# A change to a kernel

A Trainium2 kernel in raw Bass. Each change is traced through the code before it is run; then its result is given, and at the end why.

## The inputs

From the reference program:

~~~python
kernel_name = 'mk_xattn_ffn_d2_seqx_r4_e7d21c'
~~~

The reference program's inputs, by name, type and shape:

~~~text
x: float32 [4, 1024, 256]
ctx_1024: float32 [4, 154, 256]
mask_Bx1x1xS2_ik0: int32 [4, 1, 1, 154]
L0_xattn_W: float32 [256, 512]
L0_xattn_b: float32 [256]
L0_ffn_Wg: float32 [8, 256]
L0_ffn_W1: float32 [8, 512, 256]
L0_ffn_W2: float32 [8, 256, 512]
L0_ffn_W3: float32 [8, 512, 256]
L1_xattn_W_out: float32 [256, 256]
L1_ffn_w_gate: float32 [768, 256]
L1_ffn_w_up: float32 [768, 256]
L1_ffn_w_down: float32 [256, 768]
~~~

## The kernel

This version passes the check below. Parts that the changes do not touch are left out, as marked.

~~~python
from contextlib import ExitStack
import numpy as np
import concourse.bass as bass
from concourse import mybir
# ... lines 5 to 10 stand in the diff
U16 = mybir.dt.uint16
ALU = mybir.AluOpType
ACT = mybir.ActivationFunctionType
AX = mybir.AxisListType
P = 128
B, L, D = 4, 1024, 256
N = B * L
NT = N // P
BT = L // P
DC = D // P
S2 = 154
SR = S2 - P
E, CAP, H = 8, 512, 512
HC = H // P
CT = CAP // P
SEG = P // E
ROW = D + E
HEADS, HD = 16, 16
HI = 768
HIC = HI // P
DIGITS = 15
QB = 32
EPS = 1e-5
STEP = 4
NS = NT // STEP
PAIRS = HIC // 2
FT = NS * PAIRS
TB = STEP * P
FW = 2 * TB
UP = (NS - 1, NS - 2) + tuple(range(NS - 2))
KEPT = NS - 2
SPILL = 6
DOWN = (5, 7, 6, 2, 3, 4, 0, 1)
# ... lines 44 to 53 stand in the diff
    expert, pair = p % E, 4 * (p // E % 4) + p // 32
    same = expert[:, None] == expert[None, :]
    c[:, C_ID:C_ID + P] = np.eye(P)
# ... lines 57 to 68 stand in the diff
    kx = np.zeros((B, 2, 64, HEADS // 2, S2), np.float32)
    kT = heads.reshape(B, S2, HEADS // 2, 2, HD).transpose(0, 3, 4, 2, 1)
# ... lines 71 to 90 left out
class Chain:
    def __init__(self, eng, sem):
        self.eng, self.sem, self.n = eng, sem, 0
    def step(self, ins):
        ins.then_inc(self.sem, 1)
        self.n += 1
    def wait(self):
        self.eng.wait_ge(self.sem, self.n)
    def link(self, ins):
        self.step(ins)
        self.wait()
# ... lines 102 to 162 left out
    for _ in range(3):
# ... lines 164 to 166 left out
def build(nc, a, out):
    with ExitStack() as ctx:
        def sem(name):
            return ctx.enter_context(nc.semaphore(name))
        def sb(stack, name, shape, dt=F32):
            return stack.enter_context(nc.sbuf_tensor(name, shape, dt))
        bank = [ctx.enter_context(nc.psum_tensor(f"bank{i}", [P, 1024], F32)) for i in range(4)]
# ... lines 174 to 177 left out
        row_dram = nc.dram_tensor("row_dram", (N, ROW), F32, kind="Internal").ap()
        def tiles(dram):
            return dram.rearrange("(t p) d -> p t d", p=P)
        cst = sb(ctx, "cst", [P, C_END])
        ident = cst[:, C_ID:C_ID + P]
        ones = cst[:, C_ONE:C_ONE + P]
        stats = sb(ctx, "stats", [P, NT, 6])
        mean = sb(ctx, "mean", [P, NT])
        rstd = sb(ctx, "rstd", [P, NT])
# ... lines 187 to 189 left out
        idx = sb(ctx, "idx", [P, E, CT], U32)
# ... lines 191 to 198 left out
        PR, G, GH, MW, SW = HEADS // 2, 4, 4, 32, 64
# ... lines 200 to 219 left out
        def key_heads(act, raw, K, Kr, b, h):
            rows = slice(h * SW, (h + 1) * SW)
            act.wait_ge(k_in, 32 * (b + 1))
            act.activation(K[rows, :, h, :], raw[0][rows, :, 0:P], ACT.Copy, scale=any16[rows, b:b + 1]).then_inc(k_hi, 1)
            for o in range(2):
                act.activation(key_tail(Kr, rows, h, o), raw_tail(raw[0], rows, o), ACT.Copy, scale=any16[rows, b:b + 1]).then_inc(k_hi, 1)
        def key_remainders(dve, raw, K, Kr, b, h):
            rows = slice(h * SW + 32, h * SW + 48)
            dve.wait_ge(k_hi, NKH * b + 3 * h + 3)
            dve.scalar_tensor_tensor(K[rows, :, h, :], raw[0][rows, :, 0:P], any16[rows, b:b + 1], K[rows, :, h, :].bitcast(F32),
                                     ALU.mult, ALU.subtract).then_inc(k_lo, 1)
            for o in range(2):
# ... lines 232 to 243 stand in the diff
            wgT = sb(st, "wgT", [P, DC, E])
            wx1T, wx2T = sb(st, "wx1T", [P, DC, D]), sb(st, "wx2T", [P, DC, D])
# ... lines 246 to 252 stand in the diff
            raw0 = sb(st, "kraw0", [P, PR, S2]), sb(st, "kbraw0", [P, G, S2])
            mrow, mcol = sb(st, "mrow", [P, B, S2], I32), sb(st, "mcol", [P, B, 2], I32)
            va, anyv, anyb = sb(st, "va", [P, B, S2]), sb(st, "anyv", [P, B]), sb(st, "anyb", [P, B])
# ... lines 256 to 262 left out
            id_in, w1_in, ctx0_in, ctx_in, w2_in, rest_in = (sem(n + "_in") for n in "id w1 ctx0 ctx w2 rest".split())
# ... lines 264 to 270 left out
            with nc.Block() as block:
                @block.sync
                def _(sp):
# ... lines 274 to 300 left out
                    stored(0)
                    turned_rows(6)
# ... lines 303 to 311 stand in the diff
                    act.dma_start(wgT[:], a["wgT"].rearrange("(c p) e -> p c e", p=P)).then_inc(w1_in, 16)
                    act.dma_start(ctxT[:, 0], a["ctxT"][:, 0]).then_inc(ctx0_in, 16)
                    act.dma_start(wx2T[:], a["wx2T"].rearrange("(c p) e -> p c e", p=P)).then_inc(w2_in, 16)
                    act.dma_start(b_bc[:], a["b"].rearrange("(o d) -> o d", o=1).broadcast_to([P, D])).then_inc(w2_in, 16)
                    act.dma_start(xT[0][:], a["xT"][0]).then_inc(xT_in[0], 16)
# ... lines 317 to 349 left out
                def _(dve):
# ... lines 351 to 490 left out
                def _(pool):
                    for t in (K0, Kr0, Kb0):
                        pool.memset(t[:].bitcast(F32) if t.dtype == F32R else t[:], 0.0).then_inc(k_set, 1)
                    def biased_rows(t0, t1):
                        b = t0 // BT
                        pool.wait_ge(s_bias, b + 1)
                        pool.tensor_tensor(x1[:, t0:t1, :], xr[:, t0:t1, :], bias[:, b:b + 1, :].broadcast_to([P, t1 - t0, D]),
                                           ALU.add).then_inc(s_xb, 1)
                    pool.wait_ge(x_in[0], 16)
                    biased_rows(0, UT)
                    biased_rows(UT, STEP)
                    for s in range(1, NS):
                        if s % 2:
                            pool.wait_ge(s_x1, UT * 2 * (s - 1) + 1)
                        pool.wait_ge(x_in[part_of(s)], 16)
                        biased_rows(s * STEP, (s + 1) * STEP)
                    pool.wait_ge(s_xb, NS + 1)
                    pool.wait_ge(g_mask, 12)
                    masked_keys(pool, raw0, Kb0, 0)
                @block.tensor
                def _(pe):
# ... lines 512 to 572 left out
                    for k in range(2):
                        mm = pe.transpose(bank[2][:, k * P:(k + 1) * P], rx[:, k, :], ident)
                    mm.then_inc(s_sums, 1)
        NW = 2 * HIC * D + DC * HI
# ... lines 577 to 589 stand in the diff
                                        bass.IndirectOffsetOnAxis(ap=idx[:, e, k:k + 1], axis=0)).then_inc(e_got[e % 2], 16)
        def expert_weights(eng, e, i):
            for m, name in enumerate(("w1T", "w3T", "w2T")):
# ... lines 593 to 599 stand in the diff
            thr = sb(st, "thr", [P, 1], I32)
            cnt3 = sb(st, "cnt3", [P, 3])
            got = sb(st, "got", [P, 3])
            v, ex = sb(st, "v", [P, 2 * P]), sb(st, "ex", [P, 2 * P])
            junk = sb(st, "junk", [P, 2 * P])
            gt, eq, cgt, ceq = (sb(st, n, [P, 2 * P]) for n in ("gt", "eq", "cgt", "ceq"))
            slot, wt, wn16 = sb(st, "slot", [P, 2 * P]), sb(st, "wt", [P, 2 * P]), sb(st, "wn16", [P, 2 * P])
            pick = sb(st, "pick", [P, 2 * P])
# ... lines 608 to 831 stand in the diff
            QN = QT * P
            NQ = N // QN
# ... lines 834 to 837 left out
            def place(at, n):
# ... lines 839 to 892 left out
            TURN = {use: (n % 2, n // 2) for n, use in enumerate(TB_USES)}
# ... lines 894 to 897 left out
            S_ = [bank[2][:, i * QN:(i + 1) * QN] for i in range(2)]
# ... lines 899 to 927 left out
                def split(s):
                    pool.wait_ge(q_q, s * QT + QT)
                    if s:
                        wait_full(pool, "qt", s - 1, QT - 1)
                    pool.tensor_copy(qx[:, :, :, 0:HD], q[:]).then_inc(q_qx, 1)
                    pool.tensor_copy(qx[:, :, :, 2 * HD:3 * HD], q[:]).then_inc(q_qx, 1)
                    pool.wait_ge(q_qx, s * 3 + 1)
                    pool.tensor_tensor(qx[:, :, :, HD:2 * HD], q[:], qx[:, :, :, 0:HD].bitcast(F32), ALU.subtract).then_inc(q_qx, 1)
# ... lines 936 to 1311 left out
            top, top_gq, top_sq = sb(fs, "top", [P, 2]), sb(fs, "top_gq", [P, 1], I16), sb(fs, "top_sq", [P, 1], U16)
            sb(fs, "place0", [P, 4])
            with ExitStack() as first:
                uwh, uwl = (sb(first, f"uw{part}", [P, DC * HI], F32R) for part in "hl")
                ux = [sb(first, f"ux{i}", [P, 2, FW], F32R) for i in range(2)]
                low = sb(first, "low", [P, 6, FW])
# ... lines 1318 to 1320 left out
                high = sb(first, "high", [P, 16, FW])
# ... lines 1322 to 1324 left out
            oh, ol = ([sb(fs, f"o{part}{i}", [P, FW], F32R) for i in range(3)] for part in "hl")
# ... lines 1326 to 1344 left out
            PK_G, PK_U, PK_P = NS, NS + 2 * FT, NS + 3 * FT + 1
            PK_O = NS + 4 * FT + 2
# ... lines 1347 to 1624 left out
            def ffn_tensor(pe):
# ... lines 1626 to 1670 left out
                for t in range(FT):
# ... lines 1672 to 1675 left out
                    def part(o, ws, k):
# ... lines 1677 to 1697 left out
            with nc.Block() as block:
                @block.sync
                def _(sp):
# ... lines 1701 to 1706 stand in the diff
                            weights(n * 2 + i, i)
                    attention_sync(sp)
                    ffn_sync(sp)
                @block.gpsimd
                def _(pool):
                    def gathered(e):
                        if e >= 2:
                            pool.wait_ge(e_xT, e + 1)
                            pool.wait_ge(e_yw, e * CT + CT)
                        gather(pool, e, xg[e % 2])
                    def scattered(e):
                        pool.wait_ge(e_yw, e * CT + 3 * CT)
                        for k in range(CT):
                            pool.indirect_dma_start(x2_dram, bass.IndirectOffsetOnAxis(ap=idx[:, e, k:k + 1], axis=0),
# ... lines 1721 to 1726 stand in the diff
                        if e + 2 < E:
                            gathered(e + 2)
                        scattered(e)
                    attention_gpsimd(pool)
                    ffn_gpsimd(pool)
                @block.vector
                def _(dve):
                    def weights_lo(e, i, m):
                        dve.wait_ge(e_wh, e * 3 + m + 1)
                        dve.tensor_tensor(wl[i][:, m, :], w[i][:, m, :], wh[i][:, m, :].bitcast(F32), ALU.subtract).then_inc(e_wl, 1)
# ... lines 1737 to 1758 left out
                    def expert(e, i, more):
# ... lines 1760 to 1774 left out
                        dve.wait_ge(e_y, e + 3)
                        dve.wait_ge(e_free, e + 1)
                        dve.sem_inc(e_turn, 1)
# ... lines 1778 to 1790 stand in the diff
                    chained(dve, E, expert)
                    attention_vector(dve)
                    ffn_vector(dve)
                @block.scalar
                def _(act):
                    def weights_hi(e, i, m):
                        act.wait_ge(e_w[i], e * 24 + (48 - 24 * i))
                        act.wait_ge(e_y, e + 1)
                        act.copy(wh[i][:, m, :], w[i][:, m, :]).then_inc(e_wh, 1)
# ... lines 1800 to 1806 left out
                    def gates(e, i, more):
                        for c in range(HC):
                            act.wait_ge(e_h, e * HC + c + 1)
                            act.wait_ge(e_hT, e * HC + c + 1)
                            act.activation(gate[c % 2][:], bank[1][:, (c % 2) * CAP:(c % 2 + 1) * CAP],
                                           ACT.Silu).then_inc(e_gate, 1)
                            if more and c < 3:
                                weights_hi(e + 1, 1 - i, c)
# ... lines 1815 to 1830 stand in the diff
                        pe.wait_ge(e_got[i], e * (8 * CT) + (16 * CT - 8 * CT * i))
                        pe.wait_ge(e_xl, e + 1)
                        for c in range(DC):
                            for k in range(CT):
                                mm = pe.transpose(bank[0][:, c * CAP + k * P:c * CAP + (k + 1) * P],
                                                  xg[i][:, k, c * P:(c + 1) * P], ident)
                        mm.then_inc(e_xT, 1)
# ... lines 1838 to 1865 left out
def kernel(x, ctx_1024, mask_Bx1x1xS2_ik0, L0_xattn_W, L0_xattn_b, L0_ffn_Wg, L0_ffn_W1, L0_ffn_W2, L0_ffn_W3,
# ... lines 1867 to 1871 left out
    cst, grid = constants()
# ... lines 1873 to 1893 left out
~~~

## The check

Each version is built for the chip and then run in the instruction-level simulator with its race detector on. The run must end, and the outputs must be finite and agree with the reference within bounds. A version can fail by a data race, a semaphore race, a deadlock, NaN or inf, wrong values, a read of memory that it has not written, or a refusal by the build. The simulator fills memory that was never written with NaN and refuses most reads of bytes that still belong to an earlier tile.

## Change 1, to the kernel above

~~~diff
--- before.py
+++ after.py
@@ -5,6 +5,7 @@
 F32 = mybir.dt.float32
 F32R = mybir.dt.float32r
 BF16 = mybir.dt.bfloat16
+F16 = mybir.dt.float16
 I32 = mybir.dt.int32
 U32 = mybir.dt.uint32
 I16 = mybir.dt.int16
@@ -44,10 +45,10 @@
 QMAX = 32767.0
 C_ID, C_ONE, C_BLK, C_TRI = 0, P, 2 * P, 3 * P
 C_IND = 4 * P
-C_BITS = C_IND + E
-C_ROW = C_BITS + 31
-C_TILE = C_ROW + 1
-C_END = C_TILE + 2 * P
+C_END = C_IND + E
+G_TOKEN = 3 * DIGITS + 1
+G_PLACE = G_TOKEN + 2 * P
+G_END = G_PLACE + P
 def constants():
     p = np.arange(P)
     c = np.zeros((P, C_END), np.float32)
@@ -57,12 +58,12 @@
     c[:, C_BLK:C_BLK + P] = same
     c[:, C_TRI:C_TRI + P] = same & (pair[:, None] < pair[None, :])
     c[:, C_IND:C_IND + E] = expert[:, None] == np.arange(E)
-    c[:, C_BITS:C_BITS + 31] = 2.0 ** np.arange(30, -1, -1)
-    c[:, C_ROW] = p
-    c[:, C_TILE:C_TILE + 2 * P] = (2 * pair + np.arange(2)[:, None]).reshape(-1, 4).T.reshape(-1)
     c[:, C_ONE:C_ONE + P] = 1.0
     digit = (np.arange(1, 4) << (29 - 2 * np.arange(DIGITS)[:, None])).reshape(-1)
-    grid = np.broadcast_to(np.append(digit, 1).astype(np.float32), (P, 3 * DIGITS + 1)).copy()
+    grid = np.zeros((P, G_END), np.float32)
+    grid[:, 0:G_TOKEN] = np.append(digit, 1)
+    grid[:, G_TOKEN:G_PLACE] = (2 * pair + np.arange(2)[:, None]).reshape(-1) * P + p[:, None] - N // 2
+    grid[:, G_PLACE:G_END] = np.arange(P) // 4
     return c, grid
 def attention_layouts(ctx, mask):
     heads = ctx.reshape(B, S2, HEADS, HD)
@@ -232,12 +233,17 @@
                 dve.scalar_tensor_tensor(key_tail(Kr, rows, h, o), raw_tail(raw[0], rows, o), any16[rows, b:b + 1],
                                          key_tail(Kr, rows, h, o).bitcast(F32), ALU.mult, ALU.subtract).then_inc(k_lo, 1)
         x1 = sb(resid, "x1", [P, NT, D])
+        WE = DC * H
+        e0 = ctx.enter_context(ExitStack())
+        wh0, wl0 = sb(e0, "wh0", [P, 3, WE], F32R), sb(e0, "wl0", [P, 3, WE], F32R)
+        xg1 = sb(e0, "xg1", [P, CT, ROW])
         l0 = ctx.enter_context(ExitStack())
         UT = 2
         NU = NT // UT
         xn = [sb(l0, f"xn{i}", [P, STEP, D]) for i in range(2)]
         sg = sb(l0, "sg", [P, 2 * P])
         shift = sb(l0, "shift", [P, NT])
+        grid = sb(l0, "grid", [P, G_END])
         x1_out = sem("x1_out")
         with ExitStack() as st:
             RING = 4
@@ -246,7 +252,7 @@
             wgz = sb(st, "wgz", [P, DC, 56])
             b_bc, bias = sb(st, "b_bc", [P, D]), sb(st, "bias", [P, B, D])
             ctxT, csum = sb(st, "ctxT", [P, B, DC, S2]), sb(st, "csum", [P, B, DC])
-            summed = sb(st, "summed", [P, B, DC, S2])
+            summed = wh0[:].rearrange("p m w -> p (m w)")[:, 0:B * DC * S2].rearrange("p (b c s) -> p b c s", b=B, c=DC)
             xT = [sb(st, f"xT{i}", [P, STEP, DC, P]) for i in range(RING)]
             x1T = [sb(st, f"x1T{i}", [P, STEP, DC, P]) for i in range(RING)]
             rx, raw_sg = sb(st, "rx", [P, 2, P]), sb(st, "raw_sg", [P, 2 * P])
@@ -303,9 +309,10 @@
                     turned_rows(7)
                     stored(1)
                     sp.dma_start(cst[:, 2 * P:C_END], a["cst"][:, 2 * P:C_END]).then_inc(rest_in, 16)
+                    sp.dma_start(grid[:], a["grid"]).then_inc(rest_in, 16)
                     stored(2)
                     stored(3)
-                    sp.wait_ge(rest_in, 16)
+                    sp.wait_ge(rest_in, 32)
                 @block.scalar
                 def _(act):
                     act.dma_start(wx1T[:], a["wx1T"].rearrange("(c p) e -> p c e", p=P)).then_inc(w1_in, 16)
@@ -577,13 +584,14 @@
         wn = x1[:].rearrange("p t d -> p (t d)")[:, 0:NW]
         wblk = wn.rearrange("p (n q) -> p n q", q=QB)
         f_w, f_dve = sem("f_w"), sem("f_dve")
-        WE = DC * H
         flat = xr[:].rearrange("p t d -> p (t d)")
         w = [flat[:, i * 3 * WE:(i + 1) * 3 * WE].rearrange("p (m w) -> p m w", m=3) for i in range(2)]
         h = flat[:, 6 * WE:6 * WE + HC * CAP].rearrange("p (c t) -> p c t", c=HC)
         e_w = [sem(f"e_w{i}") for i in range(2)]
         xg0 = wupT[:].rearrange("p c n -> p (c n)")[:, 0:CT * ROW].rearrange("p (k r) -> p k r", k=CT)
         e_got = [sem(f"e_got{i}") for i in range(2)]
+        e_xT, e_xh, e_xl, e_h, e_gate, e_hT, e_hh, e_hl, e_y, e_yw, e_put, e_wh, e_wl = (
+            sem("e_" + n) for n in "xT xh xl h gate hT hh hl y yw put wh wl".split())
         def gather(pool, e, dst):
             for k in range(CT):
                 pool.indirect_dma_start(dst[:, k, :], None, row_dram,
@@ -593,7 +601,6 @@
                 eng.dma_start(w[i][:, m, :].rearrange("p (c h) -> p c h", c=HC if m == 2 else DC),
                               a[name][bass.ds(e, 1)].rearrange("o (c p) h -> p (o c) h", p=P)).then_inc(e_w[i], 16)
         with ExitStack() as st:
-            grid = sb(st, "grid", [P, 3 * DIGITS + 1])
             above = [sb(st, f"above{j}", [P, 2 * P]) for j in range(3)]
             cand, tail = sb(st, "cand", [P, 3], I32), sb(st, "tail", [P, 3], I32)
             base = sb(st, "base", [P, 2, 3])
@@ -608,224 +615,227 @@
             small, found = sb(st, "small", [P, 32]), sb(st, "found", [P, 2])
             sums, prior = sb(st, "sums", [P, 2]), sb(st, "prior", [P, 4])
             emax = sb(st, "emax", [1, E])
-            slotT = sb(st, "slotT", [P, 2 * P], I32)
-            hi, lo = sb(st, "hi", [P, 2 * P], I32), sb(st, "lo", [P, 2 * P], I32)
-            hi16, lo16, tile16 = (sb(st, n, [P, 2 * P], BF16) for n in ("hi16", "lo16", "tile16"))
-            hot_hi = sb(st, "hot_hi", [P, 32, 2 * P], BF16)
-            hot = sb(st, "hot", [P, 16, 2 * P], BF16)
-            hot_lo = sb(st, "hot_lo", [P, 2, 16, 2 * P], BF16)
+            CELLS, CHUNK = 2 * P // 4, 16
+            hi, lo = sb(st, "hi", [P, CELLS, 4], I16), sb(st, "lo", [P, CELLS, 4], I16)
+            token = sb(st, "token", [P, CELLS, 4], F16)
+            high_mark, low_mark = sb(st, "high_mark", [P, 32, 4], I16), sb(st, "low_mark", [P, 16, 4], I16)
+            hot_hi = sb(st, "hot_hi", [P, CELLS, 32, 4], F16)
+            hot = sb(st, "hot", [P, CELLS, 16, 4], F16)
+            hot_id = sb(st, "hot_id", [P, CELLS, 16, 4], F16)
             wT = sb(st, "wT", [P, NT, E])
-            first_row, ids = sb(st, "first_row", [P, 2, 16, 4]), sb(st, "ids", [P, 2, 16, 4])
+            ids = sb(st, "ids", [P, 2, 16, 4])
             half, cnt0, want, cnt, rowmax, negmax, star, need, sume, rsum, bits, gone, before = (small[:, i:i + 1] for i in range(13))
-            d_dve, d_cnt, d_pe, d_act, d_bits, d_out = (sem(n) for n in ("d_dve", "d_cnt", "d_pe", "d_act", "d_bits", "d_out"))
-            d_tot, d_mid, d_row, d_sum, d_hot = (sem("d_" + n) for n in "tot mid row sum hot".split())
+            d_dve, d_cnt, d_pe, d_act, d_out = (sem(n) for n in ("d_dve", "d_cnt", "d_pe", "d_act", "d_out"))
+            d_tot, d_mid, d_row, d_sum, d_hot, d_place = (sem("d_" + n) for n in "tot mid row sum hot place".split())
             d_put = [sem(f"d_put{i}") for i in range(2)]
             UNIT = [float(1 << max(29 - 2 * n, 0)) for n in range(DIGITS + 1)]
             HIGH = 12
             onesw = ones[:, 0:1].broadcast_to([P, 2 * P])
-            TOK = bank[3][:, 512:512 + 2 * P].rearrange("p (q n l e) -> p q n l e", q=2, n=2, e=4)
+            TOK = bank[3][:, 512:512 + P].rearrange("p (q l e) -> p q l e", q=2, e=4)
+            WARM = 12
             MAXES, MAXROW, PRIOR, SLOTS, EXPS, WTS, IDS, SPREAD = range(1, 9)
-            with nc.Block() as block:
-                @block.sync
-                def _(sp):
-                    sp.dma_start(grid[:], a["grid"]).then_inc(d_bits, 16)
-                    for i in range(2):
-                        expert_weights(sp, i, i)
-                    for s in range(NS):
-                        sp.wait_ge(d_row, s * STEP + STEP)
-                        sp.dma_start(tiles(row_dram)[:, s * STEP:(s + 1) * STEP, 0:D], xn[s % 2][:]).then_inc(d_put[s % 2], 16)
-                    sp.wait_ge(x1_out, 16 * B)
-                    at = 0
-                    for name, n, cols in (("w_up", HIC, D), ("w_gate", HIC, D), ("w_down", DC, HI)):
-                        sp.dma_start(wn[:, at:at + n * cols].rearrange("p (n w) -> p n w", n=n),
-                                      a[name].rearrange("(n p) w -> p n w", p=P)).then_inc(f_w, 16)
-                        at += n * cols
-                    sp.wait_ge(d_act, 4)
-                    sp.dma_start(tiles(row_dram)[:, :, D:ROW], wT[:]).then_inc(d_out, 16)
-                @block.vector
-                def _(dve):
-                    ch, tot = Chain(dve, d_dve), Chain(dve, d_tot)
-                    dve.tensor_scalar(junk[:], sg[:], 0.0, 0.0, ALU.is_ge, ALU.add, accum_out=cnt0).then_inc(d_cnt, 1)
-                    dve.tensor_reduce(rowmax, sg[:], AX.X, ALU.max).then_inc(d_mid, 1)
-                    dve.wait_ge(d_pe, 1)
-                    ch.link(dve.tensor_scalar(half, bank[1][:, 0:1], CAP - 0.5, 0.5, ALU.is_ge, ALU.subtract))
-                    ch.step(dve.tensor_scalar(v[:], sg[:], half, 2.0, ALU.mult, ALU.mult))
-                    ch.step(dve.tensor_scalar(want, half, float(2 * CAP - N - 1), 0.5 * (N + 1), ALU.mult, ALU.add))
-                    dve.wait_ge(d_bits, 16)
-                    tot.step(dve.tensor_copy(cand[:], grid[:, 0:3]))
-                    ch.step(dve.memset(found[:], 0.0))
-                    ch.step(dve.tensor_copy(tile16[:], cst[:, C_TILE:C_TILE + 2 * P]))
-                    ch.wait()
-                    def tested(n, tests):
-                        tot.wait()
-                        for j in range(tests):
-                            dve.tensor_scalar(above[j][:], v[:], cand[:, j:j + 1].bitcast(F32), 0.0, ALU.is_ge, ALU.add,
-                                              accum_out=cnt3[:, j:j + 1]).then_inc(d_cnt, 1)
-                    def counted(n, tests):
-                        dve.wait_ge(d_pe, n + 2)
-                        tot.link(dve.tensor_scalar(got[:, 0:tests], bank[1][:, 0:tests], want, 0.0, ALU.is_ge, ALU.add, accum_out=cnt))
-                    def maxima(n):
-                        if n == 1:
-                            dve.wait_ge(d_sum, MAXES)
-                            dve.tensor_reduce(emax[:], bank[2][0:1, 0:P].rearrange("o (u e) -> o e u", e=E), AX.X,
-                                              ALU.max).then_inc(d_mid, 1)
-                        if n == 2:
-                            dve.wait_ge(d_sum, MAXROW)
-                            dve.scalar_tensor_tensor(junk[:, 0:E], bank[2][:, 512:512 + E], -1.0, cst[:, C_IND:C_IND + E],
-                                                     ALU.mult, ALU.mult, accum_out=negmax).then_inc(d_mid, 1)
-                    for n in range(DIGITS + 1):
-                        tests = 3 if n < DIGITS else 1
-                        now, nxt = found[:, n % 2:n % 2 + 1], found[:, (n + 1) % 2:(n + 1) % 2 + 1]
-                        wide = 3 if n + 1 < DIGITS else 1
-                        steps = grid[:, 3 * n + 3:3 * n + 3 + wide] if n < DIGITS else None
-                        tested(n, tests)
-                        if n < DIGITS and n != HIGH - 1:
-                            ch.link(dve.tensor_scalar(base[:, n % 2, 0:wide], steps, now, None, ALU.add))
-                        maxima(n)
-                        counted(n, tests)
-                        if n < HIGH - 1:
-                            tot.step(dve.scalar_tensor_tensor(cand[:], cnt.broadcast_to([P, 3]), UNIT[n], base[:, n % 2, :], ALU.mult, ALU.add))
-                            ch.link(dve.scalar_tensor_tensor(nxt, cnt, UNIT[n], now, ALU.mult, ALU.add))
-                        elif n == HIGH - 1:
-                            tot.step(dve.scalar_tensor_tensor(thr[:], cnt, UNIT[n], now, ALU.mult, ALU.add))
-                            tot.link(dve.tensor_copy(tail[:], steps))
-                            tot.step(dve.tensor_tensor(cand[:], tail[:], thr[:].broadcast_to([P, 3]), ALU.bitwise_or))
-                            ch.link(dve.memset(nxt, 0.0))
-                        elif n < DIGITS:
-                            tot.link(dve.scalar_tensor_tensor(tail[:, 0:wide], cnt.broadcast_to([P, wide]), UNIT[n], base[:, n % 2, 0:wide],
-                                                              ALU.mult, ALU.add))
-                            tot.step(dve.tensor_tensor(cand[:, 0:wide], tail[:, 0:wide], thr[:].broadcast_to([P, wide]), ALU.bitwise_or))
-                            ch.link(dve.scalar_tensor_tensor(nxt, cnt, UNIT[n], now, ALU.mult, ALU.add))
-                        else:
-                            tot.link(dve.tensor_tensor(tail[:, 0:1], cnt, now, ALU.add))
-                            tot.link(dve.tensor_tensor(bits.bitcast(I32), tail[:, 0:1], thr[:], ALU.bitwise_or))
-                    ch.link(dve.tensor_scalar(star, bits, half, 2.0, ALU.mult, ALU.mult))
-                    ch.step(dve.tensor_scalar(gt[:], sg[:], star, 0.0, ALU.is_gt, ALU.add, accum_out=sums[:, 0:1]))
-                    dve.tensor_scalar(eq[:], sg[:], star, 0.0, ALU.is_equal, ALU.add, accum_out=sums[:, 1:2]).then_inc(d_mid, 1)
-                    ch.wait()
-                    ch.step(dve.tensor_tensor_scan(cgt[:], onesw, gt[:], 0.0, ALU.mult, ALU.add))
-                    dve.wait_ge(d_mid, 4)
-                    ch.step(dve.tensor_tensor_scan(ceq[:], onesw, eq[:], 0.0, ALU.mult, ALU.add))
-                    dve.wait_ge(d_sum, PRIOR)
-                    ch.link(dve.tensor_copy(prior[:], bank[3][:, 0:4]))
-                    ch.step(dve.scalar_tensor_tensor(gone, prior[:, 2:3], -1.0, prior[:, 1:2], ALU.mult, ALU.subtract))
-                    ch.link(dve.tensor_tensor(before, prior[:, 0:1], prior[:, 1:2], ALU.add))
-                    ch.link(dve.tensor_scalar(need, gone, float(CAP), None, ALU.add))
-                    ch.step(dve.scalar_tensor_tensor(pick[:], ceq[:], need, eq[:], ALU.is_le, ALU.mult))
-                    ch.link(dve.scalar_tensor_tensor(slot[:], ceq[:], need, cgt[:], ALU.min, ALU.add))
-                    ch.link(dve.tensor_tensor(pick[:], pick[:], gt[:], ALU.add))
-                    dve.scalar_tensor_tensor(slot[:], slot[:], before, pick[:], ALU.add, ALU.mult).then_inc(d_mid, 1)
-                    dve.wait_ge(d_act, 1)
-                    dve.tensor_tensor_reduce(wt[:], ex[:], pick[:], 1.0, 0.0, ALU.mult, ALU.add, accum_out=sume).then_inc(d_mid, 1)
-                    dve.wait_ge(d_sum, SLOTS)
-                    ch.link(dve.tensor_scalar(slotT[:].rearrange("p (e r) -> p e r", e=4), bank[0][:, 0:2 * P].rearrange("p (r e) -> p e r", e=4),
-                                              -1.0, None, ALU.add))
-                    ch.step(dve.tensor_scalar(lo[:], slotT[:], 15, None, ALU.bitwise_and))
-                    ch.link(dve.tensor_scalar(hi[:], slotT[:], 4, None, ALU.arith_shift_right))
-                    ch.step(dve.tensor_copy(lo16[:], lo[:]))
-                    ch.step(dve.tensor_copy(hi16[:], hi[:]))
-                    dve.wait_ge(d_sum, EXPS)
-                    dve.reciprocal(rsum, bank[1][:, 512:513]).then_inc(d_mid, 1)
-                    ch.wait()
-                    for place in range(16):
-                        dve.tensor_scalar(hot[:, place, :], lo16[:], float(place), None, ALU.is_equal).then_inc(d_hot, 1)
-                    for place in range(32):
-                        ch.step(dve.tensor_scalar(hot_hi[:, place, :], hi16[:], float(place), None, ALU.is_equal))
-                    dve.wait_ge(d_hot, 16)
-                    ch.link(dve.tensor_tensor(hot_lo[:, 1], hot[:], tile16[:].unsqueeze(1).broadcast_to([P, 16, 2 * P]), ALU.mult))
-                    dve.engine_nop().then_inc(d_mid, 1)
-                    dve.wait_ge(d_sum, IDS)
-                    ch.link(dve.tensor_scalar(first_row[:], TOK[:, :, 1], float(P), None, ALU.mult))
-                    dve.tensor_tensor(ids[:], TOK[:, :, 0], first_row[:], ALU.add).then_inc(d_mid, 1)
-                    dve.wait_ge(d_sum, SPREAD)
-                    dve.tensor_copy(idx[:].rearrange("p (q e) k -> p q e k", q=2),
-                                    bank[0][:, 512:512 + E * CT].rearrange("p (e q k) -> p q e k", e=4, q=2)).then_inc(d_mid, 1)
-                @block.scalar
-                def _(act):
-                    act.preload_act_table(ACT.Exp)
-                    act.wait_ge(d_mid, 3)
-                    act.activation(ex[:], sg[:], ACT.Exp, bias=negmax).then_inc(d_act, 1)
-                    act.wait_ge(d_mid, 7)
-                    act.activation(wn16[:], wt[:], ACT.Copy, scale=rsum).then_inc(d_act, 1)
-                    act.wait_ge(d_sum, WTS)
+            def search_sync(sp):
+                for i in range(2):
+                    expert_weights(sp, i, i)
+                for s in range(NS):
+                    sp.wait_ge(d_row, s * STEP + STEP)
+                    sp.dma_start(tiles(row_dram)[:, s * STEP:(s + 1) * STEP, 0:D], xn[s % 2][:]).then_inc(d_put[s % 2], 16)
+                sp.wait_ge(x1_out, 16 * B)
+                at = 0
+                for name, n, cols in (("w_up", HIC, D), ("w_gate", HIC, D), ("w_down", DC, HI)):
+                    sp.dma_start(wn[:, at:at + n * cols].rearrange("p (n w) -> p n w", n=n),
+                                  a[name].rearrange("(n p) w -> p n w", p=P)).then_inc(f_w, 16)
+                    at += n * cols
+                sp.wait_ge(d_act, 4)
+                sp.dma_start(tiles(row_dram)[:, :, D:ROW], wT[:]).then_inc(d_out, 16)
+            def search_vector(dve):
+                ch, tot = Chain(dve, d_dve), Chain(dve, d_tot)
+                dve.tensor_scalar(junk[:], sg[:], 0.0, 0.0, ALU.is_ge, ALU.add, accum_out=cnt0).then_inc(d_cnt, 1)
+                dve.tensor_reduce(rowmax, sg[:], AX.X, ALU.max).then_inc(d_mid, 1)
+                dve.wait_ge(d_pe, 1)
+                ch.link(dve.tensor_scalar(half, bank[1][:, 0:1], CAP - 0.5, 0.5, ALU.is_ge, ALU.subtract))
+                ch.step(dve.tensor_scalar(v[:], sg[:], half, 2.0, ALU.mult, ALU.mult))
+                ch.step(dve.tensor_scalar(want, half, float(2 * CAP - N - 1), 0.5 * (N + 1), ALU.mult, ALU.add))
+                tot.step(dve.tensor_copy(cand[:], grid[:, 0:3]))
+                ch.step(dve.memset(found[:], 0.0))
+                ch.wait()
+                def tested(n, tests):
+                    tot.wait()
+                    for j in range(tests):
+                        dve.tensor_scalar(above[j][:], v[:], cand[:, j:j + 1].bitcast(F32), 0.0, ALU.is_ge, ALU.add,
+                                          accum_out=cnt3[:, j:j + 1]).then_inc(d_cnt, 1)
+                def counted(n, tests):
+                    dve.wait_ge(d_pe, n + 2)
+                    tot.link(dve.tensor_scalar(got[:, 0:tests], bank[1][:, 0:tests], want, 0.0, ALU.is_ge, ALU.add, accum_out=cnt))
+                def maxima(n):
+                    if n == 1:
+                        dve.wait_ge(d_sum, MAXES)
+                        dve.tensor_reduce(emax[:], bank[2][0:1, 0:P].rearrange("o (u e) -> o e u", e=E), AX.X,
+                                          ALU.max).then_inc(d_mid, 1)
+                    if n == 2:
+                        dve.wait_ge(d_sum, MAXROW)
+                        dve.scalar_tensor_tensor(junk[:, 0:E], bank[2][:, 512:512 + E], -1.0, cst[:, C_IND:C_IND + E],
+                                                 ALU.mult, ALU.mult, accum_out=negmax).then_inc(d_mid, 1)
+                for n in range(DIGITS + 1):
+                    tests = 3 if n < DIGITS else 1
+                    now, nxt = found[:, n % 2:n % 2 + 1], found[:, (n + 1) % 2:(n + 1) % 2 + 1]
+                    wide = 3 if n + 1 < DIGITS else 1
+                    steps = grid[:, 3 * n + 3:3 * n + 3 + wide] if n < DIGITS else None
+                    tested(n, tests)
+                    if n < DIGITS and n != HIGH - 1:
+                        ch.link(dve.tensor_scalar(base[:, n % 2, 0:wide], steps, now, None, ALU.add))
+                    maxima(n)
+                    counted(n, tests)
+                    if n < HIGH - 1:
+                        tot.step(dve.scalar_tensor_tensor(cand[:], cnt.broadcast_to([P, 3]), UNIT[n], base[:, n % 2, :], ALU.mult, ALU.add))
+                        ch.link(dve.scalar_tensor_tensor(nxt, cnt, UNIT[n], now, ALU.mult, ALU.add))
+                    elif n == HIGH - 1:
+                        tot.step(dve.scalar_tensor_tensor(thr[:], cnt, UNIT[n], now, ALU.mult, ALU.add))
+                        tot.link(dve.tensor_copy(tail[:], steps))
+                        tot.step(dve.tensor_tensor(cand[:], tail[:], thr[:].broadcast_to([P, 3]), ALU.bitwise_or))
+                        ch.link(dve.memset(nxt, 0.0))
+                    elif n < DIGITS:
+                        tot.link(dve.scalar_tensor_tensor(tail[:, 0:wide], cnt.broadcast_to([P, wide]), UNIT[n], base[:, n % 2, 0:wide],
+                                                          ALU.mult, ALU.add))
+                        tot.step(dve.tensor_tensor(cand[:, 0:wide], tail[:, 0:wide], thr[:].broadcast_to([P, wide]), ALU.bitwise_or))
+                        ch.link(dve.scalar_tensor_tensor(nxt, cnt, UNIT[n], now, ALU.mult, ALU.add))
+                    else:
+                        tot.link(dve.tensor_tensor(tail[:, 0:1], cnt, now, ALU.add))
+                        tot.link(dve.tensor_tensor(bits.bitcast(I32), tail[:, 0:1], thr[:], ALU.bitwise_or))
+                ch.link(dve.tensor_scalar(star, bits, half, 2.0, ALU.mult, ALU.mult))
+                ch.step(dve.tensor_scalar(gt[:], sg[:], star, 0.0, ALU.is_gt, ALU.add, accum_out=sums[:, 0:1]))
+                dve.tensor_scalar(eq[:], sg[:], star, 0.0, ALU.is_equal, ALU.add, accum_out=sums[:, 1:2]).then_inc(d_mid, 1)
+                ch.wait()
+                ch.step(dve.tensor_tensor_scan(cgt[:], onesw, gt[:], 0.0, ALU.mult, ALU.add))
+                dve.wait_ge(d_mid, 4)
+                ch.step(dve.tensor_tensor_scan(ceq[:], onesw, eq[:], 0.0, ALU.mult, ALU.add))
+                dve.wait_ge(d_sum, PRIOR)
+                ch.link(dve.tensor_copy(prior[:], bank[3][:, 0:4]))
+                ch.step(dve.scalar_tensor_tensor(gone, prior[:, 2:3], -1.0, prior[:, 1:2], ALU.mult, ALU.subtract))
+                ch.link(dve.tensor_tensor(before, prior[:, 0:1], prior[:, 1:2], ALU.add))
+                ch.link(dve.tensor_scalar(need, gone, float(CAP), None, ALU.add))
+                ch.step(dve.scalar_tensor_tensor(pick[:], ceq[:], need, eq[:], ALU.is_le, ALU.mult))
+                ch.link(dve.scalar_tensor_tensor(slot[:], ceq[:], need, cgt[:], ALU.min, ALU.add))
+                ch.link(dve.tensor_tensor(pick[:], pick[:], gt[:], ALU.add))
+                dve.scalar_tensor_tensor(slot[:], slot[:], before, pick[:], ALU.add, ALU.mult).then_inc(d_mid, 1)
+                dve.wait_ge(d_act, 1)
+                dve.tensor_tensor_reduce(wt[:], ex[:], pick[:], 1.0, 0.0, ALU.mult, ALU.add, accum_out=sume).then_inc(d_mid, 1)
+                dve.wait_ge(d_sum, SLOTS)
+                ch.link(dve.tensor_scalar(hi[:].rearrange("p r e -> p (r e)"), bank[0][:, 0:2 * P], 1.0 / 16, -17.0 / 32, ALU.mult, ALU.add))
+                ch.link(dve.scalar_tensor_tensor(lo[:].rearrange("p r e -> p (r e)"), hi[:].rearrange("p r e -> p (r e)"), -16.0,
+                                                 bank[0][:, 0:2 * P], ALU.mult, ALU.add))
+                dve.wait_ge(d_place, 3)
+                def one_hot(c):
+                    r = slice(c * CHUNK, (c + 1) * CHUNK)
+                    dve.tensor_tensor(hot[:, r], lo[:, r].unsqueeze(2).broadcast_to([P, CHUNK, 16, 4]),
+                                      low_mark[:].unsqueeze(1).broadcast_to([P, CHUNK, 16, 4]), ALU.is_equal).then_inc(d_hot, 1)
+                    dve.tensor_tensor(hot_hi[:, r], hi[:, r].unsqueeze(2).broadcast_to([P, CHUNK, 32, 4]),
+                                      high_mark[:].unsqueeze(1).broadcast_to([P, CHUNK, 32, 4]), ALU.is_equal).then_inc(d_hot, 1)
+                    dve.wait_ge(d_hot, 3 * c + 1)
+                    dve.tensor_tensor(hot_id[:, r], hot[:, r], token[:, r].unsqueeze(2).broadcast_to([P, CHUNK, 16, 4]),
+                                      ALU.mult).then_inc(d_hot, 1)
+                one_hot(0)
+                dve.wait_ge(d_sum, EXPS)
+                dve.reciprocal(rsum, bank[1][:, 512:513]).then_inc(d_mid, 1)
+                for c in range(1, CELLS // CHUNK):
+                    one_hot(c)
+                dve.wait_ge(d_sum, IDS)
+                dve.tensor_scalar(ids[:], TOK, float(N // 2), None, ALU.add).then_inc(d_mid, 1)
+                dve.wait_ge(d_sum, SPREAD)
+                dve.tensor_copy(idx[:].rearrange("p (q e) k -> p q e k", q=2),
+                                bank[0][:, 512:512 + E * CT].rearrange("p (e q k) -> p q e k", e=4, q=2)).then_inc(d_mid, 1)
+            def search_scalar(act):
+                act.preload_act_table(ACT.Exp)
+                act.wait_ge(d_mid, 3)
+                act.activation(ex[:], sg[:], ACT.Exp, bias=negmax).then_inc(d_act, 1)
+                act.wait_ge(e_w[0], 48)
+                for m in range(3):
+                    act.copy(wh0[:, m, :], w[0][:, m, :]).then_inc(e_wh, 1)
+                act.wait_ge(d_mid, 7)
+                act.activation(wn16[:], wt[:], ACT.Copy, scale=rsum).then_inc(d_act, 1)
+                act.wait_ge(d_sum, WTS)
+                for k in range(2):
+                    act.copy(wT[:].rearrange("p (i g k) e -> p k g i e", k=2, g=4)[:, k],
+                             bank[2][:, k * P:(k + 1) * P].rearrange("p (g i e) -> p g i e", g=4, e=E)).then_inc(d_act, 1)
+                act.preload_act_table(ACT.Silu)
+            def search_gpsimd(pool):
+                pool.tensor_copy(high_mark[:].rearrange("p h e -> p (h e)"), grid[:, G_PLACE:G_END]).then_inc(d_place, 1)
+                pool.tensor_scalar(low_mark[:].rearrange("p h e -> p (h e)"), grid[:, G_PLACE:G_PLACE + P // 2], 1.0, None, ALU.add).then_inc(d_place, 1)
+                pool.tensor_copy(token[:].rearrange("p r e -> p (r e)"), grid[:, G_TOKEN:G_PLACE]).then_inc(d_place, 1)
+                for s in range(NS):
+                    if s >= 2:
+                        pool.wait_ge(d_put[s % 2], 16 * (s // 2))
+                    for k in range(STEP):
+                        t = s * STEP + k
+                        pool.tensor_scalar(xn[s % 2][:, k, :], x1[:, t, :], rstd[:, t:t + 1], shift[:, t:t + 1],
+                                           ALU.mult, ALU.add).then_inc(d_row, 1)
+                for m in range(3):
+                    pool.wait_ge(e_wh, m + 1)
+                    pool.tensor_tensor(wl0[:, m, :], w[0][:, m, :], wh0[:, m, :].bitcast(F32), ALU.subtract).then_inc(e_wl, 1)
+                for i in range(2):
+                    pool.wait_ge(d_put[i], 16 * (NS // 2))
+                pool.wait_ge(d_out, 16)
+                pool.wait_ge(d_mid, 9)
+                gather(pool, 0, xg0)
+            def search_tensor(pe):
+                blk, tri = cst[:, C_BLK:C_BLK + P], cst[:, C_TRI:C_TRI + P]
+                def halves(dst, src):
                     for k in range(2):
-                        act.copy(wT[:].rearrange("p (i g k) e -> p k g i e", k=2, g=4)[:, k],
-                                 bank[2][:, k * P:(k + 1) * P].rearrange("p (g i e) -> p g i e", g=4, e=E)).then_inc(d_act, 1)
-                    act.wait_ge(d_hot, 16)
-                    act.activation(hot_lo[:, 0], hot[:], ACT.Copy, scale=cst[:, C_ROW:C_ROW + 1]).then_inc(d_act, 1)
-                @block.gpsimd
-                def _(pool):
-                    for s in range(NS):
-                        if s >= 2:
-                            pool.wait_ge(d_put[s % 2], 16 * (s // 2))
-                        for k in range(STEP):
-                            t = s * STEP + k
-                            pool.tensor_scalar(xn[s % 2][:, k, :], x1[:, t, :], rstd[:, t:t + 1], shift[:, t:t + 1],
-                                               ALU.mult, ALU.add).then_inc(d_row, 1)
-                    for i in range(2):
-                        pool.wait_ge(d_put[i], 16 * (NS // 2))
-                    pool.wait_ge(d_out, 16)
-                    pool.wait_ge(d_mid, 10)
-                    gather(pool, 0, xg0)
-                @block.tensor
-                def _(pe):
-                    blk, tri = cst[:, C_BLK:C_BLK + P], cst[:, C_TRI:C_TRI + P]
-                    def halves(dst, src):
-                        for k in range(2):
-                            mm = pe.transpose(dst[:, k * P:(k + 1) * P], src[:, k * P:(k + 1) * P], ident)
-                        mm.then_inc(d_sum, 1)
-                    pe.wait_ge(d_cnt, 1)
-                    pe.matmul(bank[1][:, 0:1], blk, cnt0, start=True, stop=True).then_inc(d_pe, 1)
-                    for n in range(DIGITS + 1):
-                        tests = 3 if n < DIGITS else 1
-                        pe.wait_ge(d_cnt, 3 * n + tests + 1)
-                        pe.matmul(bank[1][:, 0:tests], blk, cnt3[:, 0:tests], start=True, stop=True).then_inc(d_pe, 1)
-                        if n == 0:
-                            pe.wait_ge(d_mid, 1)
-                            pe.transpose(bank[2][0:1, 0:P], rowmax, ident).then_inc(d_sum, 1)
-                        if n == 1:
-                            pe.wait_ge(d_mid, 2)
-                            pe.matmul(bank[2][:, 512:512 + E], ones[0:1, :], emax[:], start=True, stop=True).then_inc(d_sum, 1)
-                    pe.wait_ge(d_mid, 4)
-                    pe.matmul(bank[3][:, 0:2], tri, sums[:], start=True, stop=True)
-                    pe.matmul(bank[3][:, 2:4], blk, sums[:], start=True, stop=True).then_inc(d_sum, 1)
-                    pe.wait_ge(d_mid, 5)
-                    halves(bank[0], slot)
-                    pe.wait_ge(d_mid, 6)
-                    pe.matmul(bank[1][:, 512:513], blk, sume, start=True, stop=True).then_inc(d_sum, 1)
-                    pe.wait_ge(d_act, 2)
-                    halves(bank[2], wn16)
-                    pe.wait_ge(d_mid, 8)
-                    pe.wait_ge(d_act, 5)
-                    for r in range(2 * P // 4):
-                        q = r % 2
-                        mm = pe.matmul(bank[3][:, 512 + q * P:512 + (q + 1) * P], hot_hi[:].rearrange("p h (e r) -> p (h e) r", e=4)[:, :, r],
-                                       hot_lo[:].rearrange("p n l (e r) -> p (n l e) r", e=4)[:, :, r],
-                                       start=(r == 0), stop=(r >= 62), skip_group_check=True)
+                        mm = pe.transpose(dst[:, k * P:(k + 1) * P], src[:, k * P:(k + 1) * P], ident)
                     mm.then_inc(d_sum, 1)
-                    pe.wait_ge(d_mid, 9)
-                    for e in range(4):
-                        for g in range(CT):
-                            mm = pe.matmul(bank[0][32 * g:32 * g + 32, 512 + 2 * CT * e:512 + 2 * CT * (e + 1)],
-                                           ident.rearrange("p (h e) -> p h e", e=4)[:, :, e], ids[:, :, CT * g:CT * g + CT, e],
-                                           start=True, stop=True, skip_group_check=True)
-                    mm.then_inc(d_sum, 1)
+                pe.wait_ge(d_cnt, 1)
+                pe.matmul(bank[1][:, 0:1], blk, cnt0, start=True, stop=True).then_inc(d_pe, 1)
+                for n in range(DIGITS + 1):
+                    tests = 3 if n < DIGITS else 1
+                    pe.wait_ge(d_cnt, 3 * n + tests + 1)
+                    pe.matmul(bank[1][:, 0:tests], blk, cnt3[:, 0:tests], start=True, stop=True).then_inc(d_pe, 1)
+                    if n == 0:
+                        pe.wait_ge(d_mid, 1)
+                        pe.transpose(bank[2][0:1, 0:P], rowmax, ident).then_inc(d_sum, 1)
+                    if n == 1:
+                        pe.wait_ge(d_mid, 2)
+                        pe.matmul(bank[2][:, 512:512 + E], ones[0:1, :], emax[:], start=True, stop=True).then_inc(d_sum, 1)
+                pe.wait_ge(d_mid, 4)
+                pe.matmul(bank[3][:, 0:2], tri, sums[:], start=True, stop=True)
+                pe.matmul(bank[3][:, 2:4], blk, sums[:], start=True, stop=True).then_inc(d_sum, 1)
+                pe.wait_ge(d_mid, 5)
+                halves(bank[0], slot)
+                pe.wait_ge(d_mid, 6)
+                pe.matmul(bank[1][:, 512:513], blk, sume, start=True, stop=True).then_inc(d_sum, 1)
+                pe.wait_ge(d_act, 2)
+                halves(bank[2], wn16)
+                for r in range(CELLS):
+                    q = r % 2
+                    if r % CHUNK == 0:
+                        pe.wait_ge(d_hot, 3 * (r // CHUNK) + 3)
+                    mm = pe.matmul(bank[3][:, 512 + q * 64:512 + (q + 1) * 64], hot_hi[:, r].rearrange("p h e -> p (h e)"),
+                                   hot_id[:, r].rearrange("p l e -> p (l e)"), start=(r == 0), stop=(r >= CELLS - 2), skip_group_check=True)
+                mm.then_inc(d_sum, 1)
+                pe.wait_ge(d_mid, 8)
+                for e in range(4):
+                    for g in range(CT):
+                        mm = pe.matmul(bank[0][32 * g:32 * g + 32, 512 + 2 * CT * e:512 + 2 * CT * (e + 1)],
+                                       ident.rearrange("p (h e) -> p h e", e=4)[:, :, e], ids[:, :, CT * g:CT * g + CT, e],
+                                       start=True, stop=True, skip_group_check=True)
+                mm.then_inc(d_sum, 1)
+                for n in range(WARM):
+                    pe.matmul(bank[1][:, 0:512], hot_hi[:, n].rearrange("p h e -> p (h e)"),
+                              hot_id[:, 8 * n % 48:8 * n % 48 + 8].rearrange("p r l e -> p (r l e)"), start=True, stop=True)
         l0.close()
         with ExitStack() as st:
             se = st.enter_context(ExitStack())
             wi = x1[:].rearrange("p t d -> p (t d)")[:, NW:NW + NW // 2].bitcast(I16)
             QE = NW // QB // E
             wmax, winv = sb(se, "wmax", [P, QE]), sb(se, "winv", [P, QE])
-            wh, wl = ([sb(se, f"w{part}{i}", [P, 3, WE], F32R) for i in range(2)] for part in "hl")
+            wh, wl = [wh0, sb(se, "wh1", [P, 3, WE], F32R)], [wl0, sb(se, "wl1", [P, 3, WE], F32R)]
             xh, xl = ([sb(se, f"x{part}{i}", [P, DC, CAP], F32R) for i in range(2)] for part in "hl")
             hh, hl = (sb(se, f"h{part}", [P, HC, CAP], F32R) for part in "hl")
-            xg = [xg0, sb(se, "xg1", [P, CT, ROW])]
+            xg = [xg0, xg1]
             yw = [wdownT[:].rearrange("p c d -> p (c d)")[:, 0:CT * D].rearrange("p (k d) -> p k d", k=CT),
                   sb(se, "yw1", [P, CT, D])]
             gate = [wgateT[:].rearrange("p c n -> p (c n)")[:, i * CAP:(i + 1) * CAP] for i in range(2)]
             se.close()
-            e_xT, e_xh, e_xl, e_h, e_gate, e_hT, e_hh, e_hl, e_y, e_yw, e_put, e_wh, e_wl = (
-                sem("e_" + n) for n in "xT xh xl h gate hT hh hl y yw put wh wl".split())
+            e0.close()
             e_free = sem("e_free")
             e_turn = sem("e_turn")
             QT = 4
@@ -1701,6 +1711,7 @@
                     def weights(e, i):
                         sp.wait_ge(e_wl, e * 3 + 3)
                         expert_weights(sp, e, i)
+                    search_sync(sp)
                     sp.wait_ge(e_got[1], 16 * CT)
                     with sp.Fori(1, E // 2, 1) as n:
                         for i in range(2):
@@ -1721,6 +1732,7 @@
                                                     yw[e % 2][:, k, :], None, compute_op=ALU.add).then_inc(e_put, 16)
                         pool.wait_ge(e_put, e * (16 * CT) + 16 * CT)
                         pool.sem_inc(e_free, 1)
+                    search_gpsimd(pool)
                     pool.sem_inc(e_free, 2)
                     gathered(1)
                     for e in range(E):
@@ -1778,13 +1790,12 @@
                         for k in range(CT):
                             dve.tensor_scalar(yw[i][:, k, :], bank[3][:, k * D:(k + 1) * D], xg[i][:, k, bass.ds(D + e, 1)],
                                               None, ALU.mult).then_inc(e_yw, 1)
+                    search_vector(dve)
                     dve.sem_inc(e_hT, 2)
                     dve.sem_inc(e_hl, HC)
                     dve.sem_inc(e_yw, 2 * CT)
                     dve.sem_inc(e_wl, 6)
                     dve.sem_inc(e_xl, 1)
-                    for m in range(3):
-                        weights_lo(0, 0, m)
                     rows_lo(0, 0)
                     dve.wait_ge(f_w, 48)
                     dve.sem_inc(f_dve, 1)
@@ -1815,16 +1826,15 @@
                             h_hi(e, c)
                         if more:
                             rows_hi(e + 1, 1 - i)
-                    act.preload_act_table(ACT.Silu)
+                    search_scalar(act)
                     act.sem_inc(e_xh, 1)
-                    for m in range(3):
-                        weights_hi(0, 0, m)
                     rows_hi(0, 0)
                     chained(act, E, gates)
                     attention_scalar(act)
                     ffn_scalar(act)
                 @block.tensor
                 def _(pe):
+                    search_tensor(pe)
                     pe.sem_inc(e_xT, 2)
                     pe.sem_inc(e_y, 2)
                     def turned(e, i):
~~~

### Trace

1. Hunks in order.
 - `F16` is added.
 - Constants: `C_END` shrinks. `G_TOKEN=46`, `G_PLACE=302`, `G_END=430`. `grid` gains tokens and places.
 - `wh0`, `wl0`, `xg1` go to the new stack `e0` and `grid` to `l0`. `summed` becomes a view of `wh0`.
 - A second DMA is added on `rest_in`, with wait 32.
 - The `e_*` semaphores are created earlier.
 - The search is rewritten: I16 `hi`, `lo` and marks, F16 one-hots, `d_hot` per chunk, new `d_place`, 12 warm matmuls into bank[1]. `d_bits` and `C_TILE` go.
 - The search's own Block becomes five functions called inside the later Block. `wh0` is made by Scalar inside the search, `wl0` by GpSimd.
 - Expert buffers: index 0 of `wh`/`wl` and `xg1` come from `e0`.
 - `weights_hi(0,0,m)` and `weights_lo(0,0,m)` go.

2. Constants. `pair` is 0..15, so tile is 0..31 and a token is 128*tile + p - 2048, in -2048..2047. Every such integer is exact in fp16. The column order is k*128 + j with tile 2*pair(j)+k, and `halves(bank[0], slot)` puts slot[j, k*128+p] at column k*128+j. Token and slot agree.

3. Does the split into `hi` and `lo` hold? `hi = s/16 - 17/32`, stored as I16. s=1 gives -0.469 and s=16 gives 0.469, both 0 under rounding to nearest. s=17 gives 0.531, so 1. s=512 gives 31.47, so 31. s=0 gives -0.531, so -1. Then `lo = s - 16*hi` is 1..16, and `low_mark` is place+1, 1..16. An unpicked s=0 has lo=16 but hi=-1, which no `high_mark` 0..31 equals. Truncation would break s=17; the Trainium skill does not say which conversion is used. The offset fits rounding only, so a small doubt stays.

4. Operands. `hi` reads one PSUM tensor, and `lo` reads I16 SBUF plus one PSUM tensor, within the one-PSUM-input rule. Outputs are in SBUF. `one_hot` uses [P,16,16,4] and [P,16,32,4], three free dims, as many as the tensor-tensor layout has. GpSimd touches only SBUF.

5. One-hot loop. Chunk 0: hot gives `d_hot` 1, hot_hi 2, wait for 1, hot_id 3. Chunk 1: hot gives 4, wait for 4. Chunk 3 ends at 12. All increments come from Vector, a strict FIFO. PE waits 3, 6, 9, 12 at r=0, 16, 32, 48. `token` and the marks are written by GpSimd and covered by `d_place` 3. `lo` and `hi` are linked. Closed.

6. PSUM group. r=0 has start and clears the whole 2 KiB bank bank[3][:,512:1024]. r=1 (q=1) finds clear bits and overwrites 64 other columns. r=2..63 accumulate. `TOK` is `(q l e)` with 2*16*4=128 columns, as written. Only one token falls in each picked slot, and adding 2048 restores the id. The cross terms with unequal e are multiplied by the zeros of `ident` in the spread. Closed.

7. Semaphore counts. `d_mid`: rowmax 1, maxima 2 and 3, eq 4, slot 5, wt 6, rsum 7, ids 8, idx 9. PE waits 8, GpSimd 9, Scalar 7. `d_act`: ex 1, wn16 2, wT 3 and 4; SP waits 4. `d_sum` keeps 1..8. Nothing printed waits for the removed `d_act` 5 or `d_mid` 10.

8. Deadlock? Scalar, after ex, waits `e_w[0]` 48, from SP's first three DMAs. GpSimd waits `e_wh` 1..3 from Scalar. Vector waits EXPS, for which PE needs only `d_mid` 6, already issued. SP's `d_row` waits come before GpSimd's `e_wh` waits. No cycle.

9. `grid` is loaded in the first Block, and SP waits for the full 32 of two DMAs. A wait for 16 by another engine would be ambiguous, but none is printed. Vector and GpSimd read after that Block's end, so dropping `d_bits` is harmless.

10. The barrier between search and experts is gone, while their tensors share bytes. Offsets from the `l0` base, packed:
 - Search: xn 0-8192, sg and grid to 11064, above to 14136, small arrays to 27588, hot_hi to 43972, hot to 52164, hot_id to 60356, wT to 61380, ids to 61892.
 - Experts: wmax/winv to 144, wh1 to 12432, wl1 to 24720, xh to 32912, xl to 41104, hh to 49296, hl to 57488, yw1 to 61584.

 Can `rows_hi(0,0)` overwrite hot_hi under the warm matmuls? Its input comes from the transposes in bank[0], which follow the warm matmuls on PE, and `mm.then_inc(e_xT, 1)` sits on the last transpose. Matmuls complete in program order. `pe.sem_inc(e_xT, 2)` may fire early, but is only the offset. The waits inside `rows_hi` are left out.

11. xn read by SP's DMA against wh1? wh1 is written in `gates(0)`, after expert 0's matmuls, after `e_got[0]`, after gather 0. GpSimd issues that gather only after `d_put`, `d_out` and `d_mid` 9. The same chain covers wT, ex, wn16, sg and grid. Gather 1 writes `xg1`, which lies in `e0` apart from every search buffer. wh0 and wl0, written during the search, are also in `e0`. Closed.

12. PSUM. The warm matmuls write bank[1][:,0:512], last read in `counted`, before `d_mid` 4. The transposes write bank[0] after gather 0, so after the idx copy. bank[2] is read by Scalar before `d_act` 4, which gates `d_out`. Warm reads: hot_hi 0..11, hot_id 0..47, all written. Moving size is 8*64=512. Closed.

13. `e_wl` now has two incrementers: Vector's `sem_inc(e_wl, 6)` and GpSimd's three. Can SP's wait of 9 for expert 2 be met without GpSimd? Vector reaches 9 alone only with expert 1's three increments, which need `e_wh` at 4 and up, written in `gates(0)`. That needs gather 0, which is behind the three subtractions on GpSimd's queue. SP has also waited for gather 1. A wait for 7 needs the 6 and at least one of GpSimd's. The Trainium skill warns that consecutive Pool instructions are no barrier between cores, and no wait on `e_wl` stands before the gather, so on the printed lines alone this rests on queue order and the long path after it. PE's wait is left out. This stays the weakest ordering.

14. `summed` takes 4*2*154=1232 of wh0's 3072 elements. It is now F32R rather than F32, and its uses are left out. The first Block ends before Scalar rewrites wh0, so no race follows.

15. The search functions are called late, so a name rebound in the left-out attention code would change them. None of the printed rebindings (`low`, `high`, `top`, `QT`, `S_`) is used by them. Attention buffers now start at `e0`'s base; their placement against experts 6 and 7 is left out. The first Block grows by about 24 KiB, with no total that can be formed.

16. Weighing: counts, values and shared bytes close on the printed lines. The riskiest new access is expert 0's write of xh0 over hot_hi, closed by `mm.then_inc(e_xT, 1)` behind the warm matmuls. The two-engine `e_wl` is the main remaining danger, a possible semaphore race, followed by unseen space and names. The forecast is a pass.

Verdict before the run: it passes the check (chance of passing: 69 in 100).

### Result

The version passed the check. It also gave the right result on a Trainium2 chip.

## Why change 1 passed

A near version was refused by the build:

~~~text
AssertionError: ran out of SBUF while allocating tensor high (dt.float32[128, 16, 1024]); need 65536B, have 65120B (base=164224, top=229344)
  line 1906, in kernel: build(nc, aps, out)
  line 1336, in build: high = sb(first, "high", [P, 16, FW])
  line 177, in sb: return stack.enter_context(nc.sbuf_tensor(name, shape, dt))
~~~

From that version to this one (the hunks that bear on the fault; 7 others are left out):

~~~diff
--- before.py
+++ after.py
@@ -46,10 +46,8 @@
 C_ID, C_ONE, C_BLK, C_TRI = 0, P, 2 * P, 3 * P
 C_IND = 4 * P
-C_BITS = C_IND + E
-C_ROW = C_BITS + 31
-C_TOKEN = C_ROW + 1
-C_HIGH = C_TOKEN + 2 * P
-C_LOW = C_HIGH + P
-C_END = C_LOW + P // 2
+C_END = C_IND + E
+G_TOKEN = 3 * DIGITS + 1
+G_PLACE = G_TOKEN + 2 * P
+G_END = G_PLACE + P
 def constants():
     p = np.arange(P)
@@ -248,4 +244,5 @@
         sg = sb(l0, "sg", [P, 2 * P])
         shift = sb(l0, "shift", [P, NT])
+        grid = sb(l0, "grid", [P, G_END])
         x1_out = sem("x1_out")
         with ExitStack() as st:
@@ -620,7 +617,7 @@
             emax = sb(st, "emax", [1, E])
             CELLS, CHUNK = 2 * P // 4, 16
-            slotT, hi, lo = (sb(st, n, [P, CELLS, 4], I16) for n in ("slotT", "hi", "lo"))
+            hi, lo = sb(st, "hi", [P, CELLS, 4], I16), sb(st, "lo", [P, CELLS, 4], I16)
             token = sb(st, "token", [P, CELLS, 4], F16)
-            high, low = sb(st, "high_places", [P, 32, 4], I16), sb(st, "low_places", [P, 16, 4], I16)
+            high_mark, low_mark = sb(st, "high_mark", [P, 32, 4], I16), sb(st, "low_mark", [P, 16, 4], I16)
             hot_hi = sb(st, "hot_hi", [P, CELLS, 32, 4], F16)
             hot = sb(st, "hot", [P, CELLS, 16, 4], F16)
@@ -765,7 +760,7 @@
                 act.preload_act_table(ACT.Silu)
             def search_gpsimd(pool):
-                pool.tensor_copy(high[:].rearrange("p h e -> p (h e)"), cst[:, C_HIGH:C_HIGH + P]).then_inc(d_place, 1)
-                pool.tensor_copy(low[:].rearrange("p h e -> p (h e)"), cst[:, C_LOW:C_LOW + P // 2]).then_inc(d_place, 1)
-                pool.tensor_copy(token[:].rearrange("p r e -> p (r e)"), cst[:, C_TOKEN:C_TOKEN + 2 * P]).then_inc(d_place, 1)
+                pool.tensor_copy(high_mark[:].rearrange("p h e -> p (h e)"), grid[:, G_PLACE:G_END]).then_inc(d_place, 1)
+                pool.tensor_scalar(low_mark[:].rearrange("p h e -> p (h e)"), grid[:, G_PLACE:G_PLACE + P // 2], 1.0, None, ALU.add).then_inc(d_place, 1)
+                pool.tensor_copy(token[:].rearrange("p r e -> p (r e)"), grid[:, G_TOKEN:G_PLACE]).then_inc(d_place, 1)
                 for s in range(NS):
                     if s >= 2:
~~~

The tightest place is `high`, [P, 16, FW] in F32: 16 × 1024 × 4 = 65536 B per partition. The near version had 65120 B there, so it was short by 416 B.

The lines that differ explain this. `cst` lives in `ctx` for the whole kernel. In the near version `C_END` was 520 + 31 + 1 + 256 + 128 + 64 = 1000 columns, or 4000 B. Here `C_END = C_IND + E` is 520 columns, or 2080 B. That returns 1920 B, so about 67040 B would be free, 1504 B more than needed. Tokens and places now sit in `grid`, which is allocated in `l0`. `l0.close()` gives its 1720 B back before `high` is allocated. `e0.close()` likewise returns `wh0`, `wl0` and `xg1`. The rule is the builder's and comes from the message: a tensor needs its bytes free while all open stacks still hold theirs.

The same edit renames `high` and `low` to `high_mark` and `low_mark`. The search functions are called after `high = sb(first, "high", [P, 16, FW])` rebinds the name in `build`, so the old names would have reached the FFN tensors. That second fault is not run: the build stopped first.

The trace in hindsight. The forecast was right. The decision rested on steps 5 to 13, whose counts and offsets recount correctly: `d_hot` 3, 6, 9, 12, and xh0 at 24720 to 28816 over hot_hi from 27588. The space risk at `high` was never closed. Step 1 noted that `C_END` shrinks, but no step turned that into bytes held for the whole kernel, and step 16 left "unseen space" open. Step 15 met the rebinding hazard and cleared it from printed names. Steps 10, 13, 14 and 15 lean in part on left-out lines, and step 3 leaves the conversion open. The build settles space. The correct result on the chip supports rounding to nearest in step 3. It does not prove the `e_wl` ordering of step 13 on every schedule.

To carry over. When a change moves constants or defers functions past later allocations, add up the bytes held by tensors on the outermost stack at the largest late allocation, and check that no name the deferred functions read is rebound before they are called.
